# A change to a kernel

A Trainium2 kernel in raw Bass. Each change is traced through the code before it is run; then its result is given, and at the end why.

## The inputs

From the reference program:

~~~python
kernel_name = 'mk_dlrm_tower_d1_rec_r8_d11b2b'
~~~

The reference program's inputs, by name, type and shape:

~~~text
dense_ctx: float32 [512, 16]
ids: int32 [512, 32]
tbl_0: float32 [1000, 16]
tbl_1: float32 [1000, 16]
tbl_2: float32 [1250, 16]
tbl_3: float32 [125000, 16]
tbl_4: float32 [1000, 16]
tbl_5: float32 [125000, 16]
tbl_6: float32 [1250, 16]
tbl_7: float32 [125000, 16]
tbl_8: float32 [1000, 16]
tbl_9: float32 [125000, 16]
tbl_10: float32 [125000, 16]
tbl_11: float32 [125000, 16]
tbl_12: float32 [125000, 16]
tbl_13: float32 [12500, 16]
tbl_14: float32 [125000, 16]
tbl_15: float32 [1000, 16]
tbl_16: float32 [12500, 16]
tbl_17: float32 [1000, 16]
tbl_18: float32 [1000, 16]
tbl_19: float32 [1250, 16]
tbl_20: float32 [1000, 16]
tbl_21: float32 [1000, 16]
tbl_22: float32 [1250, 16]
tbl_23: float32 [1000, 16]
tbl_24: float32 [1250, 16]
tbl_25: float32 [1000, 16]
tbl_26: float32 [1250, 16]
tbl_27: float32 [12500, 16]
tbl_28: float32 [1000, 16]
tbl_29: float32 [12500, 16]
tbl_30: float32 [12500, 16]
tbl_31: float32 [12500, 16]
W_top1: float32 [208, 512]
b_top1: float32 [512]
W_top2: float32 [512, 256]
b_top2: float32 [256]
W_top3: float32 [256, 1]
L0_rec_W0: float32 [32, 32, 64]
L0_rec_W1: float32 [32, 64, 64]
L0_rec_W2: float32 [32, 64, 64]
~~~

## The kernel

This version passes the check below.

~~~python
from contextlib import ExitStack
import concourse.bass as bass
from concourse import mybir
F32 = mybir.dt.float32
I32 = mybir.dt.int32
ALU = mybir.AluOpType
ACT = mybir.ActivationFunctionType
AX = mybir.AxisListType
BATCH, FIELDS, DIM = 512, 32, 16
HID = 64
P = 128
TILES = BATCH // P
ROW = DIM * P
CH = 512
PC = 2 * CH
PAIRS = 2 * TILES
KT = FIELDS * HID // P
UNIT = 2
UNITS = KT // UNIT
DENSE = 16
TOP1, TOP2 = 512, 256
M1, M2 = TOP1 // P, TOP2 // P
A_STEP, B_STEP, B_LEFT = 2, 1, 5
L0_TILES = ((0, 1), (2,), (4, 5))
L0_HALVED = (0, 4)
L0_COLS = 6
WRAP = A_STEP * 15 + B_STEP * 7 + KT
X0ROWS = A_STEP * 15 + B_LEFT * 7 + 1
W0_COLS = A_STEP * 15 + B_STEP * 7 + L0_COLS
NU = 14
ZR = 4
PZR = 2
HOT = ((18, 20, 22, 24), (0, 26), (2,), (1,), (25,), (17, 19, 21, 23))
HP, HOT_C = 125, 10
HOT_TABLES = [t for group in HOT for t in group]
COLD = [t for t in range(FIELDS) if t not in HOT_TABLES]
EVEN_GROUPS = sum(group[0] % 2 == 0 for group in HOT)
def hot_place(t):
    return 2 * DIM * (t % 8 // 2), t // 8, t % 2
assert all(t % 2 == (n >= EVEN_GROUPS) for n, group in enumerate(HOT) for t in group)
assert all(len({hot_place(t)[0] for t in group}) == len(group) for group in HOT)
POOL_AT = {(1, 0): (), (2, 0): (3, 6)}
for _p in range(1, PAIRS):
    POOL_AT[1, _p] = (2, 5) if _p < 5 else (2, 5, 7)
    POOL_AT[2, _p] = (3, 6) if _p < 5 else (3, 5, 7)
GATHERS = {(1, 0): 6, (2, 0): 6, (1, 1): 8, (2, 1): 8, (1, 2): 8, (2, 2): 7, (1, 3): 8, (2, 3): 7, (1, 4): 6}
assert sum(GATHERS.values()) == 2 * FIELDS
TRANSPOSE_AT, DENSE_AT, MLP3_AT = 5, 4, 1
class Job:
    def __init__(self, number, layer, pair):
        self.number, self.layer, self.pair = number, layer, pair
        self.bank = number % 2
        self.units = []
class Unit:
    def __init__(self, pos, tiles, on_pool, index, contracted):
        self.pos, self.tiles, self.on_pool, self.index, self.contracted = pos, tiles, on_pool, index, contracted
def plan():
    order = [(0, 0)]
    for p in range(PAIRS):
        order.append((1, p))
        if p + 1 < PAIRS:
            order.append((0, p + 1))
        order.append((2, p))
    jobs, made, contracted = {}, {True: 0, False: 0}, 0
    for number, (layer, p) in enumerate(order):
        job = jobs[layer, p] = Job(number, layer, p)
        tiles = L0_TILES if layer == 0 else [(UNIT * u, UNIT * u + 1) for u in range(UNITS)]
        for pos, ts in enumerate(tiles):
            on_pool = layer > 0 and pos in POOL_AT[layer, p]
            contracted += 1
            job.units.append(Unit(pos, ts, on_pool, made[on_pool], contracted))
            made[on_pool] += 1
        job.end = contracted
    return jobs
JOBS = plan()
ORDER = sorted(JOBS.values(), key=lambda j: j.number)
CONTRACTED = {(u.on_pool, u.index): u.contracted for j in ORDER for u in j.units}
def slot_of(p, u):
    return (UNITS * p + u) % NU
def loads_of(p, u):
    return 16 * UNIT * ((UNITS * p + u) // NU + 1)
def program(nc, dense_ctx, ids, tables, w_top1, b_top1, w_top2, b_top2, w_top3, w0, w1, w2, out):
    ctx = ExitStack()
    with ctx:
        def sb(name, shape, dt=F32):
            return ctx.enter_context(nc.sbuf_tensor(name, shape, dt))
        def sem(name):
            return ctx.enter_context(nc.semaphore(name))
        x0_dram = nc.dram_tensor("x0_dram", (TILES, X0ROWS, ROW), F32)
        w0_a = nc.dram_tensor("w0_a", (X0ROWS, W0_COLS, HID), F32)
        w0_b = nc.dram_tensor("w0_b", (X0ROWS, W0_COLS, HID), F32)
        w_h = [nc.dram_tensor(f"w_h{n}", (HID, WRAP, HID), F32) for n in range(2)]
        idx = sb("idx", [P, TILES, FIELDS], I32)
        emb = sb("emb", [P, 2, FIELDS * DIM])
        dctx = sb("dctx", [P, TILES, DENSE])
        ident = sb("ident", [P, P])
        x0t = sb("x0t", [P, 4, P])
        left = sb("left", [P, PC])
        ring = sb("ring", [P, NU, UNIT, PC])
        z = sb("z", [P, ZR, UNIT, PC])
        pz = sb("pz", [P, PZR, UNIT, PC])
        xdup = sb("xdup", [P, 2, PC])
        xs = sb("xs", [P, 2, CH])
        zp = sb("zp", [P, 3, 2, P])
        zin = sb("zin", [P, 3, P])
        dense_t = sb("dense_t", [DENSE, P])
        h1 = sb("h1", [P, M1, P])
        h2 = sb("h2", [P, M2, P])
        yrow = sb("yrow", [1, P])
        w0s = sb("w0s", [P, L0_COLS, HID])
        wl = sb("wl", [P, 2, KT, HID])
        wt1 = sb("wt1", [P, 3, TOP1])
        wt1d = sb("wt1d", [DENSE, TOP1])
        wt2 = sb("wt2", [P, M1, TOP2])
        wt3 = sb("wt3", [P, M2])
        bt1 = sb("bt1", [P, M1])
        bt2 = sb("bt2", [P, M2])
        w0_parts = pz[:, 1, 0, 0:2 * L0_COLS * HID].rearrange("p (s t k) -> p s t k", s=2, k=HID)
        ring_flat = ring.rearrange("p s t c -> p (s t c)")
        used = 0
        def borrow(words):
            nonlocal used
            used += words
            assert used <= NU * UNIT * PC
            return ring_flat[0:HP, used - words:used]
        used += P * FIELDS
        ids_bc = ring_flat[:, 0:used].bitcast(I32).rearrange("p (b t) -> p b t", t=FIELDS)
        row_no = borrow(2 * HOT_C).bitcast(I32).rearrange("p (k c) -> p k c", k=2)
        hot_c = {t: tables[t].shape[0] // HP for t in HOT_TABLES}
        assert all(tables[t].shape[0] == HP * c and c <= HOT_C for t, c in hot_c.items())
        hot_sizes = sorted(set(hot_c.values()))
        assert len(hot_sizes) <= 2
        hot_rows = {t: borrow(c * DIM).rearrange("p (c d) -> p c d", d=DIM) for t, c in hot_c.items()}
        odd_words = sum(c for t, c in hot_c.items() if t % 2) * 2 * DIM
        hot_odd = borrow(odd_words).rearrange("p (c d) -> p c d", d=2 * DIM)
        odd_at = {}
        for t in HOT_TABLES:
            if t % 2:
                odd_at[t] = sum(hot_c[u] for u in odd_at)
        onehot = {t: borrow(c * P).rearrange("p (c b) -> p c b", b=P) for t, c in hot_c.items()}
        y_ps = ctx.enter_context(nc.psum_tensor("y_ps", [P, 2, CH], F32))
        x_ps = ctx.enter_context(nc.psum_tensor("x_ps", [P, 2, PC], F32))
        t_ps = ctx.enter_context(nc.psum_tensor("t_ps", [P, 4, P], F32))
        m_ps = ctx.enter_context(nc.psum_tensor("m_ps", [P, 4, P], F32))
        hot_ps = [m_ps[:, :, :], y_ps[:, 1, :].rearrange("p (q b) -> p q b", b=P)]
        ids_loaded = sem("ids_loaded")
        dctx_loaded = sem("dctx_loaded")
        ids_spread = sem("ids_spread")
        hot_loaded = [sem(f"hot_loaded{n}") for n in range(len(HOT))]
        hot_zeroed = sem("hot_zeroed")
        numbered = sem("numbered")
        onehot_made = sem("onehot_made")
        hot_mm = sem("hot_mm")
        hot_shifted = sem("hot_shifted")
        hot_copied = sem("hot_copied")
        hot_summed = sem("hot_summed")
        gathered = [sem(f"gathered{n}") for n in range(2)]
        x0_transposed = sem("x0_transposed")
        x0t_ready = sem("x0t_ready")
        x0_stored = sem("x0_stored")
        left_loaded = sem("left_loaded")
        unit_loaded = [sem(f"unit_loaded{n}") for n in range(NU)]
        z_made = sem("z_made")
        pz_made = sem("pz_made")
        contracted = sem("contracted")
        x_ready = sem("x_ready")
        xdup_ready = sem("xdup_ready")
        xs_ready = sem("xs_ready")
        dsum_done = sem("dsum_done")
        zin_ready = sem("zin_ready")
        h1_mm = sem("h1_mm")
        h1_ready = sem("h1_ready")
        h2_mm = sem("h2_mm")
        h2_ready = sem("h2_ready")
        y_mm = sem("y_mm")
        y_copied = sem("y_copied")
        y_stored = sem("y_stored")
        dense_transposed = sem("dense_transposed")
        dense_ready = sem("dense_ready")
        ident_zeroed = sem("ident_zeroed")
        ident_ready = sem("ident_ready")
        w0_copied = sem("w0_copied")
        w0_loaded = sem("w0_loaded")
        w0_summed = sem("w0_summed")
        w_copied = sem("w_copied")
        w_loaded = sem("w_loaded")
        wt_loaded = sem("wt_loaded")
        STORES = 3
        block = ctx.enter_context(nc.Block())
        @block.sync
        def _(sp):
            def load_left(p):
                sp.dma_start(left[:, :], bass.AP(x0_dram, (p // 2) * X0ROWS * ROW + p % 2 * PC,
                                                 [[A_STEP * ROW, 16], [B_LEFT * ROW, 8], [1, PC]])).then_inc(left_loaded, 16)
            def load_unit(p, u):
                slot = slot_of(p, u)
                for j in range(UNIT):
                    sp.dma_start(ring[:, slot, j, :],
                                 bass.AP(x0_dram, ((p // 2) * X0ROWS + UNIT * u + j) * ROW + p % 2 * PC,
                                         [[A_STEP * ROW, 16], [B_STEP * ROW, 8], [1, PC]])).then_inc(unit_loaded[slot], 16)
            sp.dma_start(idx[:, :, :], bass.AP(ids.tensor, 0, [[FIELDS, P], [P * FIELDS, TILES], [1, FIELDS]])).then_inc(ids_loaded, 16)
            sp.dma_start(ids_bc, bass.AP(ids.tensor, 0, [[0, P], [FIELDS, P], [1, FIELDS]])).then_inc(ids_spread, 16)
            for n, group in enumerate(HOT):
                for t in group:
                    sp.dma_start(hot_rows[t], tables[t].rearrange("(p c) d -> p c d", p=HP)).then_inc(hot_loaded[n], 16)
            for c in range(2):
                sp.dma_start(wt1[HID * c:HID * (c + 1), :, :], w_top1[0:3 * HID, :].rearrange("(l k) n -> k l n", l=3)).then_inc(wt_loaded, 16)
            sp.dma_start(wt1d[:, :], w_top1[3 * HID:3 * HID + DENSE, :]).then_inc(wt_loaded, 16)
            sp.dma_start(wt2[:, :, :], w_top2.rearrange("(t p) n -> p t n", p=P)).then_inc(wt_loaded, 16)
            with nc.allow_non_contiguous_dma(reason="a few hundred words, once"):
                sp.dma_start(wt3[:, :], w_top3.rearrange("(t p) o -> p (t o)", p=P)).then_inc(wt_loaded, 16)
                sp.dma_start(bt1[:, :], b_top1.rearrange("(t p) -> p t", p=P)).then_inc(wt_loaded, 16)
                sp.dma_start(bt2[:, :], b_top2.rearrange("(t p) -> p t", p=P)).then_inc(wt_loaded, 16)
            sp.dma_start(dctx[:, :, :], dense_ctx.rearrange("(t p) n -> p t n", p=P)).then_inc(dctx_loaded, 16)
            sp.wait_ge(w0_copied, 10 * 16)
            for s, w in enumerate((w0_a, w0_b)):
                sp.dma_start(w0_parts[:, s, :, :],
                             bass.AP(w, 0, [[A_STEP * (W0_COLS + 1) * HID, 16], [(B_LEFT * W0_COLS + B_STEP) * HID, 8], [1, L0_COLS * HID]])).then_inc(w0_loaded, 16)
            sp.wait_ge(w_copied, 4 * 16)
            for n in range(2):
                for up in range(2):
                    sp.dma_start(wl[HID * up:HID * (up + 1), n, :, :],
                                 bass.AP(w_h[n], 8 * A_STEP * up * HID, [[(8 * WRAP + A_STEP) * HID, 8], [(WRAP + B_STEP) * HID, 8], [1, KT * HID]])).then_inc(w_loaded, 16)
            for p in range(PAIRS):
                if p % 2 == 0:
                    sp.wait_ge(x0_stored, 16 * STORES * (p // 2 + 1))
                if p > 0:
                    sp.wait_ge(z_made, JOBS[0, p - 1].units[-1].index + 1)
                load_left(p)
                for u in range(UNITS):
                    before = UNITS * p + u - NU
                    if before >= 0:
                        old = JOBS[2, before // UNITS].units[before % UNITS]
                        if old.on_pool:
                            sp.wait_ge(pz_made, old.index + 1)
                        else:
                            sp.wait_ge(z_made, old.index + 1)
                    load_unit(p, u)
            sp.wait_ge(y_stored, 16 * TILES)
        @block.gpsimd
        def _(pool):
            pool.memset(ident[:, :], 0.0).then_inc(ident_zeroed, 1)
            pool.wait_ge(ident_zeroed, 1)
            pool.affine_select(out=ident[:, :], in_=ident[:, :], compare_op=ALU.not_equal, fill=1.0,
                               base=0, pattern=[[-1, P]], channel_multiplier=1).then_inc(ident_ready, 1)
            for k, c in enumerate(hot_sizes):
                pool.iota(row_no[:, k, 0:c], pattern=[[1, c]], base=0, channel_multiplier=c).then_inc(numbered, 1)
            def gather(tile, ts):
                for t in ts:
                    pool.indirect_dma_start(out=emb[:, tile % 2, DIM * t:DIM * (t + 1)], out_offset=None, in_=tables[t],
                                            in_offset=bass.IndirectOffsetOnAxis(ap=idx[:, tile, t:t + 1], axis=0)).then_inc(gathered[tile % 2], 16)
            pool.wait_ge(hot_zeroed, 1)
            pool.wait_ge(ids_loaded, 16)
            gather(0, COLD)
            gather(1, range(FIELDS))
            at = 0
            for p in range(PAIRS):
                for layer in (1, 2):
                    job = JOBS[layer, p]
                    for unit in job.units:
                        if not unit.on_pool:
                            continue
                        pool.wait_ge(xdup_ready, 2 * p + layer)
                        slot = slot_of(p, unit.pos)
                        pool.wait_ge(unit_loaded[slot], loads_of(p, unit.pos))
                        if unit.index >= PZR:
                            pool.wait_ge(contracted, CONTRACTED[True, unit.index - PZR])
                        pool.tensor_tensor(out=pz[:, unit.index % PZR, :, :],
                                           in0=xdup[:, layer - 1, None, :].broadcast_to([P, UNIT, PC]),
                                           in1=ring[:, slot, :, :], op=ALU.mult).then_inc(pz_made, 1)
                    for _ in range(GATHERS.get((layer, p), 0)):
                        tile, t = 2 + at // FIELDS, at % FIELDS
                        if t == 0:
                            pool.wait_ge(x0_transposed, tile - 1)
                        gather(tile, (t,))
                        at += 1
        @block.vector
        def _(dve):
            def l0(p):
                dve.wait_ge(left_loaded, 16 * (p + 1))
                for unit in JOBS[0, p].units:
                    first, n = unit.tiles[0], len(unit.tiles)
                    slot = slot_of(p, first // UNIT)
                    dve.wait_ge(unit_loaded[slot], loads_of(p, first // UNIT))
                    if unit.index >= ZR:
                        dve.wait_ge(contracted, CONTRACTED[False, unit.index - ZR])
                    dve.tensor_tensor(out=z[:, unit.index % ZR, 0:n, :], in0=left[:, None, :].broadcast_to([P, n, PC]),
                                      in1=ring[:, slot, 0:n, :], op=ALU.mult).then_inc(z_made, 1)
            def layer_units(layer, p, hooks):
                dve.wait_ge(x_ready, 2 * p + layer)
                n = 0
                for unit in JOBS[layer, p].units:
                    if unit.on_pool:
                        continue
                    slot = slot_of(p, unit.pos)
                    dve.wait_ge(unit_loaded[slot], loads_of(p, unit.pos))
                    if unit.index >= ZR:
                        dve.wait_ge(contracted, CONTRACTED[False, unit.index - ZR])
                    dve.tensor_tensor(out=z[:, unit.index % ZR, :, :],
                                      in0=x_ps[:, layer - 1, None, :].broadcast_to([P, UNIT, PC]),
                                      in1=ring[:, slot, :, :], op=ALU.mult).then_inc(z_made, 1)
                    n += 1
                    if n in hooks:
                        hooks[n]()
            def sums(layer, p):
                number = JOBS[layer, p].number
                dve.wait_ge(xs_ready, number + 1)
                dve.tensor_reduce(out=zp[:, layer, p % 2, :], in_=xs[:, number % 2, :].rearrange("p (d b) -> p b d", b=P),
                                  op=ALU.add, axis=AX.X).then_inc(dsum_done, 1)
                if p % 2 == 1:
                    dve.wait_ge(dsum_done, number + 1)
                    if p > 1:
                        dve.wait_ge(h1_mm, p // 2)
                    dve.tensor_tensor(out=zin[:, layer, :], in0=zp[:, layer, 0, :], in1=zp[:, layer, 1, :], op=ALU.add).then_inc(zin_ready, 1)
            for area in (emb[:, 0, :], hot_odd, hot_ps[0], hot_ps[1]):
                dve.memset(area, 0.0).then_inc(hot_zeroed, 1)
            dve.wait_ge(numbered, len(hot_sizes))
            dve.wait_ge(ids_spread, 16)
            for t in HOT_TABLES:
                k, c = hot_sizes.index(hot_c[t]), hot_c[t]
                dve.tensor_tensor(out=onehot[t], in0=ids_bc[0:HP, None, :, t].broadcast_to([HP, c, P]),
                                  in1=row_no[:, k, 0:c, None].broadcast_to([HP, c, P]), op=ALU.is_equal).then_inc(onehot_made, 1)
            dve.wait_ge(w0_loaded, 2 * 16)
            dve.tensor_tensor(out=w0s[:, :, :], in0=w0_parts[:, 0, :, :], in1=w0_parts[:, 1, :, :], op=ALU.add).then_inc(w0_summed, 1)
            dve.wait_ge(w0_summed, 1)
            for c in L0_HALVED:
                dve.tensor_scalar_mul(w0s[:, c, :], w0s[:, c, :], 0.5).then_inc(w0_summed, 1)
            dve.wait_ge(hot_mm, len(HOT))
            dve.wait_ge(hot_copied, 1)
            dve.tensor_tensor(out=x0t[:, :, :], in0=x0t[:, :, :], in1=hot_ps[1], op=ALU.add).then_inc(hot_summed, 1)
            dve.wait_ge(hot_summed, 1)
            dve.wait_ge(x0_transposed, 1)
            dve.tensor_tensor(out=x0t[:, :, :], in0=x0t[:, :, :], in1=t_ps[:, :, :], op=ALU.add).then_inc(x0t_ready, 1)
            l0(0)
            for p in range(PAIRS):
                layer_units(1, p, {3: lambda: sums(2, p - 1) if p else sums(0, 0)})
                if p + 1 < PAIRS:
                    l0(p + 1)
                    layer_units(2, p, {2: lambda: sums(1, p), 5: lambda: sums(0, p + 1)})
                else:
                    layer_units(2, p, {2: lambda: sums(1, p)})
                    sums(2, p)
        @block.scalar
        def _(act):
            def spread(bank, src):
                for dst, done in ((x_ps, x_ready), (xdup, xdup_ready)):
                    for c in range(2):
                        for half in range(2):
                            op = act.activation(dst[HID * half:HID * (half + 1), src, CH * c:CH * (c + 1)],
                                                y_ps[HID * c:HID * (c + 1), bank, :], ACT.Relu)
                    op.then_inc(done, 1)
            def evac(layer, p):
                job = JOBS[layer, p]
                act.wait_ge(contracted, job.end)
                if layer < 2:
                    spread(job.bank, layer)
                if job.number >= 2:
                    act.wait_ge(dsum_done, job.number - 1)
                act.activation(xs[:, job.number % 2, :], y_ps[:, job.bank, :], ACT.Relu).then_inc(xs_ready, 1)
            def store_x0(tile):
                act.wait_ge(x0t_ready, tile + 1)
                base = tile * X0ROWS * ROW
                for row in (0, FIELDS):
                    act.dma_start(bass.AP(x0_dram, base + row * ROW, [[P, P], [8 * ROW, 4], [1, P]]), x0t[:, :, :]).then_inc(x0_stored, 16)
                rest = X0ROWS - 2 * FIELDS
                act.dma_start(bass.AP(x0_dram, base + 2 * FIELDS * ROW, [[P, rest * DIM], [1, P]]), x0t[0:rest * DIM, 0, :]).then_inc(x0_stored, 16)
            def copy_x0(tile):
                act.wait_ge(x0_transposed, tile + 1)
                act.wait_ge(x0_stored, 16 * STORES * tile)
                act.activation(x0t[:, :, :], t_ps[:, :, :], ACT.Copy).then_inc(x0t_ready, 1)
            def top1(n):
                act.wait_ge(h1_mm, n)
                for m in range(M1):
                    op = act.activation(h1[:, m, :], m_ps[:, m, :], ACT.Relu, bias=bt1[:, m:m + 1])
                op.then_inc(h1_ready, 1)
            def top2(n):
                act.wait_ge(h2_mm, n)
                for m in range(M2):
                    op = act.activation(h2[:, m, :], m_ps[:, m, :], ACT.Relu, bias=bt2[:, m:m + 1])
                op.then_inc(h2_ready, 1)
            def top3(n):
                act.wait_ge(y_mm, n)
                if n > 1:
                    act.wait_ge(y_stored, 16 * (n - 1))
                act.activation(yrow[:, :], m_ps[0:1, 0, :], ACT.Copy).then_inc(y_copied, 1)
                act.wait_ge(y_copied, n)
                act.dma_start(out[P * (n - 1):P * n, :].rearrange("b o -> o b"), yrow[:, :]).then_inc(y_stored, 16)
            wrap, rest = W0_COLS - FIELDS, X0ROWS - 2 * FIELDS
            pitch = W0_COLS * HID
            for at, n in ((0, FIELDS), (FIELDS, wrap)):
                act.dma_start(bass.AP(w0_a, at * HID, [[pitch, FIELDS], [FIELDS * pitch, 2], [1, n * HID]]),
                              bass.AP(w0.tensor, 0, [[FIELDS * HID, FIELDS], [0, 2], [1, n * HID]])).then_inc(w0_copied, 16)
                act.dma_start(bass.AP(w0_a, 2 * FIELDS * pitch + at * HID, [[pitch, rest], [1, n * HID]]),
                              bass.AP(w0.tensor, 0, [[FIELDS * HID, rest], [1, n * HID]])).then_inc(w0_copied, 16)
                for row, m in ((0, FIELDS), (FIELDS, FIELDS), (2 * FIELDS, rest)):
                    act.dma_start(bass.AP(w0_b, row * pitch + at * HID, [[pitch, m], [HID, n], [1, HID]]),
                                  bass.AP(w0.tensor, 0, [[HID, m], [FIELDS * HID, n], [1, HID]])).then_inc(w0_copied, 16)
            for n, w in enumerate((w1, w2)):
                for at, rows in ((0, FIELDS), (FIELDS, WRAP - FIELDS)):
                    act.dma_start(bass.AP(w_h[n], at * HID, [[WRAP * HID, HID], [HID, rows], [1, HID]]),
                                  bass.AP(w.tensor, 0, [[HID, HID], [HID * HID, rows], [1, HID]])).then_inc(w_copied, 16)
            act.wait_ge(hot_zeroed, 2)
            for n, group in enumerate(HOT):
                act.wait_ge(hot_loaded[n], 16 * len(group))
                for t in group:
                    if t % 2:
                        act.activation(hot_odd[:, odd_at[t]:odd_at[t] + hot_c[t], DIM:2 * DIM], hot_rows[t], ACT.Copy).then_inc(hot_shifted, 1)
            act.wait_ge(hot_mm, EVEN_GROUPS)
            act.activation(x0t[:, :, :], hot_ps[0], ACT.Copy).then_inc(hot_copied, 1)
            store_x0(0)
            act.wait_ge(wt_loaded, 7 * 16)
            evac(0, 0)
            for p in range(PAIRS):
                t = p // 2
                evac(1, p)
                if p % 2 == 0 and t > 0:
                    top1(t)
                if p % 2 == 1 and t > 0:
                    top2(t)
                if p + 1 < PAIRS:
                    evac(0, p + 1)
                if p % 2 == 1 and t > 0:
                    top3(t)
                if p % 2 == 0 and t + 1 < TILES:
                    copy_x0(t + 1)
                    store_x0(t + 1)
                evac(2, p)
                if p % 2 == 0:
                    act.wait_ge(dense_transposed, t + 1)
                    if t > 0:
                        act.wait_ge(h1_mm, t)
                    act.activation(dense_t[:, :], m_ps[0:DENSE, 1, :], ACT.Copy).then_inc(dense_ready, 1)
            top1(TILES)
            top2(TILES)
            top3(TILES)
        @block.tensor
        def _(pe):
            def tile_mms(bank, weights, products, start, stop):
                for c in range(2):
                    op = pe.matmul(y_ps[HID * c:HID * (c + 1), bank, :], weights, products[:, CH * c:CH * (c + 1)],
                                   start=start, stop=stop)
                return op
            def keep_warm(n):
                for _ in range(n):
                    pe.matmul(x_ps[:, 0, 0:CH], wl[:, 1, 0:2, :].rearrange("p t k -> p (t k)"), wl[:, 0, 0:CH // HID, :], start=True, stop=True)
            def transposes(tile):
                pe.wait_ge(gathered[tile % 2], 16 * (len(COLD) if tile == 0 else FIELDS * (tile // 2 + 1) - (FIELDS - len(COLD)) * (tile % 2 == 0)))
                pe.wait_ge(x0t_ready, tile)
                for q in range(4):
                    op = pe.transpose(t_ps[:, q, :], emb[:, tile % 2, P * q:P * (q + 1)], ident[:, :])
                op.then_inc(x0_transposed, 1)
            def job(layer, p, middle={}):
                j = JOBS[layer, p]
                if j.number >= 2:
                    pe.wait_ge(xs_ready, j.number - 1)
                for unit in j.units:
                    if unit.pos in middle:
                        middle[unit.pos]()
                    if unit.on_pool:
                        pe.wait_ge(pz_made, unit.index + 1)
                        src = pz[:, unit.index % PZR, :, :]
                    else:
                        pe.wait_ge(z_made, unit.index + 1)
                        src = z[:, unit.index % ZR, :, :]
                    for k, c in enumerate(unit.tiles):
                        weights = w0s[:, c, :] if layer == 0 else wl[:, layer - 1, c, :]
                        op = tile_mms(j.bank, weights, src[:, k, :], unit.pos == 0 and k == 0,
                                      unit is j.units[-1] and k == len(unit.tiles) - 1)
                    op.then_inc(contracted, 1)
            def mlp1_begin(n):
                pe.wait_ge(y_copied, n - 1)
                pe.wait_ge(zin_ready, 3 * n - 1)
                pe.wait_ge(dense_ready, n)
                for m in range(M1):
                    cols = slice(P * m, P * (m + 1))
                    pe.matmul(m_ps[:, m, :], wt1d[:, cols], dense_t[:, :], start=m == 0, stop=False, skip_group_check=True)
                    for lay in range(2):
                        pe.matmul(m_ps[:, m, :], wt1[:, lay, cols], zin[:, lay, :], start=False, stop=False, skip_group_check=True)
            def mlp1_end(n):
                pe.wait_ge(zin_ready, 3 * n)
                for m in range(M1):
                    op = pe.matmul(m_ps[:, m, :], wt1[:, 2, P * m:P * (m + 1)], zin[:, 2, :], start=False, stop=True, skip_group_check=True)
                op.then_inc(h1_mm, 1)
            def mlp1(n):
                pe.wait_ge(zin_ready, 3 * n)
                pe.wait_ge(dense_ready, n)
                for m in range(M1):
                    cols = slice(P * m, P * (m + 1))
                    for lay in range(3):
                        pe.matmul(m_ps[:, m, :], wt1[:, lay, cols], zin[:, lay, :], start=lay == 0, stop=False)
                    op = pe.matmul(m_ps[:, m, :], wt1d[:, cols], dense_t[:, :], start=False, stop=True)
                op.then_inc(h1_mm, 1)
            def mlp2(n, dense):
                pe.wait_ge(h1_ready, n)
                pe.wait_ge(dense_ready, dense)
                for m in range(M2):
                    for t in range(M1):
                        op = pe.matmul(m_ps[:, m, :], wt2[:, t, P * m:P * (m + 1)], h1[:, t, :], start=t == 0, stop=t == M1 - 1)
                op.then_inc(h2_mm, 1)
            def mlp3(n):
                pe.wait_ge(h2_ready, n)
                for t in range(M2):
                    op = pe.matmul(m_ps[0:1, 0, :], wt3[:, t:t + 1], h2[:, t, :], start=t == 0, stop=t == M2 - 1)
                op.then_inc(y_mm, 1)
            def dense(t):
                pe.wait_ge(dctx_loaded, 16)
                if t > 0:
                    pe.wait_ge(h1_ready, t)
                pe.transpose(m_ps[0:DENSE, 1, :], dctx[:, t, :], ident[:, :]).then_inc(dense_transposed, 1)
            pe.wait_ge(ident_ready, 1)
            pe.wait_ge(hot_zeroed, 4)
            done = odd = 0
            for n, group in enumerate(HOT):
                done += len(group)
                odd += sum(t % 2 for t in group)
                pe.wait_ge(hot_loaded[n], 16 * len(group))
                if odd:
                    pe.wait_ge(hot_shifted, odd)
                pe.wait_ge(onehot_made, done)
                for c in range(HOT_C):
                    for t in group:
                        if c < hot_c[t]:
                            row, q, upper = hot_place(t)
                            rows = hot_odd[:, odd_at[t] + c, :] if upper else hot_rows[t][:, c, :]
                            width = 2 * DIM if upper else DIM
                            op = pe.matmul(hot_ps[upper][row:row + width, q, :], rows, onehot[t][:, c, :], start=c == 0, stop=c == hot_c[t] - 1)
                op.then_inc(hot_mm, 1)
            pe.wait_ge(w_loaded, 4 * 16)
            transposes(0)
            keep_warm(6)
            pe.wait_ge(w0_summed, 1 + len(L0_HALVED))
            job(0, 0)
            pe.wait_ge(wt_loaded, 7 * 16)
            for p in range(PAIRS):
                t = p // 2
                if p % 2 == 0:
                    job(1, p)
                    if t > 0:
                        mlp1(t)
                    job(0, p + 1)
                    job(2, p, {TRANSPOSE_AT: lambda: transposes(t + 1)} if t + 1 < TILES else {})
                else:
                    job(1, p, {DENSE_AT: lambda: dense(t)})
                    if t > 0:
                        mlp2(t, t + 1)
                    if p + 1 < PAIRS:
                        job(0, p + 1)
                    job(2, p, {MLP3_AT: lambda: mlp3(t)} if t > 0 else {})
            mlp1_begin(TILES)
            mlp1_end(TILES)
            keep_warm(1)
            mlp2(TILES, TILES)
            mlp3(TILES)
def kernel(**inputs):
    import numpy as np
    import concourse.bacc as bacc
    from concourse.bass_utils import run_bass_kernel_spmd
    nc = bacc.Bacc("TRN2", target_bir_lowering=False, num_devices=1, dynamic_dma_scratch_size=8192)
    arrays, args = {}, {}
    for name, value in inputs.items():
        a = np.ascontiguousarray(value)
        arrays[f"in_{name}"] = a
        args[name] = nc.dram_tensor(f"in_{name}", a.shape, mybir.dt.from_np(a.dtype), kind="ExternalInput").ap()
    out = nc.dram_tensor("out_0", (BATCH, 1), F32, kind="ExternalOutput").ap()
    program(nc, args["dense_ctx"], args["ids"], [args[f"tbl_{t}"] for t in range(FIELDS)],
            args["W_top1"], args["b_top1"], args["W_top2"], args["b_top2"], args["W_top3"],
            args["L0_rec_W0"], args["L0_rec_W1"], args["L0_rec_W2"], out)
    return run_bass_kernel_spmd(nc, [arrays], core_ids=[0]).results[0]["out_0"]
~~~

## The check

Each version is built for the chip and then run in the instruction-level simulator with its race detector on. The run must end, and the outputs must be finite and agree with the reference within bounds. A version can fail by a data race, a semaphore race, a deadlock, NaN or inf, wrong values, a read of memory that it has not written, or a refusal by the build. The simulator fills memory that was never written with NaN and refuses most reads of bytes that still belong to an earlier tile.

## Change 1, to the kernel above

~~~diff
--- before.py
+++ after.py
@@ -46,34 +46,54 @@
 GATHERS = {(1, 0): 6, (2, 0): 6, (1, 1): 8, (2, 1): 8, (1, 2): 8, (2, 2): 7, (1, 3): 8, (2, 3): 7, (1, 4): 6}
 assert sum(GATHERS.values()) == 2 * FIELDS
 TRANSPOSE_AT, DENSE_AT, MLP3_AT = 5, 4, 1
+LATE = 4
 class Job:
-    def __init__(self, number, layer, pair):
-        self.number, self.layer, self.pair = number, layer, pair
-        self.bank = number % 2
-        self.units = []
+    def __init__(self, layer, pair):
+        self.layer, self.pair, self.units, self.number = layer, pair, [], 3 * PAIRS
+        self.spread = 0 if layer == 1 and pair == PAIRS - 1 else layer
 class Unit:
     def __init__(self, pos, tiles, on_pool, index, contracted):
         self.pos, self.tiles, self.on_pool, self.index, self.contracted = pos, tiles, on_pool, index, contracted
+def segments():
+    yield 0, 0, 0, len(L0_TILES)
+    for p in range(PAIRS - 2):
+        yield 1, p, 0, UNITS
+        yield 0, p + 1, 0, len(L0_TILES)
+        yield 2, p, 0, UNITS
+    p = PAIRS - 2
+    yield 1, p, 0, UNITS
+    yield 0, p + 1, 0, len(L0_TILES)
+    yield 2, p, 0, LATE
+    yield 1, p + 1, 0, UNITS
+    yield 2, p, LATE, UNITS
+    yield 2, p + 1, 0, UNITS
 def plan():
-    order = [(0, 0)]
-    for p in range(PAIRS):
-        order.append((1, p))
-        if p + 1 < PAIRS:
-            order.append((0, p + 1))
-        order.append((2, p))
-    jobs, made, contracted = {}, {True: 0, False: 0}, 0
-    for number, (layer, p) in enumerate(order):
-        job = jobs[layer, p] = Job(number, layer, p)
+    jobs, made, contracted, ended = {}, {True: 0, False: 0}, 0, []
+    bank_of_last = [None, None]
+    for layer, p, lo, hi in segments():
+        if lo == 0:
+            job = jobs[layer, p] = Job(layer, p)
+            job.bank = min((0, 1), key=lambda b: -1 if bank_of_last[b] is None else bank_of_last[b].number)
+            job.after = bank_of_last[job.bank]
+            bank_of_last[job.bank] = job
+        job = jobs[layer, p]
         tiles = L0_TILES if layer == 0 else [(UNIT * u, UNIT * u + 1) for u in range(UNITS)]
-        for pos, ts in enumerate(tiles):
+        for pos in range(lo, hi):
             on_pool = layer > 0 and pos in POOL_AT[layer, p]
             contracted += 1
-            job.units.append(Unit(pos, ts, on_pool, made[on_pool], contracted))
+            job.units.append(Unit(pos, tiles[pos], on_pool, made[on_pool], contracted))
             made[on_pool] += 1
-        job.end = contracted
+        if hi == len(tiles):
+            job.end, job.number = contracted, len(ended)
+            ended.append(job)
+    n = 0
+    for job in ended:
+        n += job.layer < 2
+        job.spreads = n
     return jobs
 JOBS = plan()
 ORDER = sorted(JOBS.values(), key=lambda j: j.number)
+SEGMENTS = list(segments())
 CONTRACTED = {(u.on_pool, u.index): u.contracted for j in ORDER for u in j.units}
 def slot_of(p, u):
     return (UNITS * p + u) % NU
@@ -254,21 +274,21 @@
             gather(0, COLD)
             gather(1, range(FIELDS))
             at = 0
-            for p in range(PAIRS):
-                for layer in (1, 2):
-                    job = JOBS[layer, p]
-                    for unit in job.units:
+            for layer, p, lo, hi in SEGMENTS:
+                if layer > 0:
+                    source = JOBS[layer - 1, p]
+                    for unit in JOBS[layer, p].units[lo:hi]:
                         if not unit.on_pool:
                             continue
-                        pool.wait_ge(xdup_ready, 2 * p + layer)
+                        pool.wait_ge(xdup_ready, source.spreads)
                         slot = slot_of(p, unit.pos)
                         pool.wait_ge(unit_loaded[slot], loads_of(p, unit.pos))
                         if unit.index >= PZR:
                             pool.wait_ge(contracted, CONTRACTED[True, unit.index - PZR])
                         pool.tensor_tensor(out=pz[:, unit.index % PZR, :, :],
-                                           in0=xdup[:, layer - 1, None, :].broadcast_to([P, UNIT, PC]),
+                                           in0=xdup[:, source.spread, None, :].broadcast_to([P, UNIT, PC]),
                                            in1=ring[:, slot, :, :], op=ALU.mult).then_inc(pz_made, 1)
-                    for _ in range(GATHERS.get((layer, p), 0)):
+                    for _ in range(GATHERS.get((layer, p), 0) if hi == UNITS else 0):
                         tile, t = 2 + at // FIELDS, at % FIELDS
                         if t == 0:
                             pool.wait_ge(x0_transposed, tile - 1)
@@ -286,10 +306,11 @@
                         dve.wait_ge(contracted, CONTRACTED[False, unit.index - ZR])
                     dve.tensor_tensor(out=z[:, unit.index % ZR, 0:n, :], in0=left[:, None, :].broadcast_to([P, n, PC]),
                                       in1=ring[:, slot, 0:n, :], op=ALU.mult).then_inc(z_made, 1)
-            def layer_units(layer, p, hooks):
-                dve.wait_ge(x_ready, 2 * p + layer)
+            def layer_units(layer, p, lo=0, hi=UNITS, hooks={}):
+                source = JOBS[layer - 1, p]
+                dve.wait_ge(x_ready, source.spreads)
                 n = 0
-                for unit in JOBS[layer, p].units:
+                for unit in JOBS[layer, p].units[lo:hi]:
                     if unit.on_pool:
                         continue
                     slot = slot_of(p, unit.pos)
@@ -297,11 +318,11 @@
                     if unit.index >= ZR:
                         dve.wait_ge(contracted, CONTRACTED[False, unit.index - ZR])
                     dve.tensor_tensor(out=z[:, unit.index % ZR, :, :],
-                                      in0=x_ps[:, layer - 1, None, :].broadcast_to([P, UNIT, PC]),
+                                      in0=x_ps[:, source.spread, None, :].broadcast_to([P, UNIT, PC]),
                                       in1=ring[:, slot, :, :], op=ALU.mult).then_inc(z_made, 1)
                     n += 1
-                    if n in hooks:
-                        hooks[n]()
+                    for job in hooks.get(n, ()):
+                        sums(*job)
             def sums(layer, p):
                 number = JOBS[layer, p].number
                 dve.wait_ge(xs_ready, number + 1)
@@ -332,28 +353,32 @@
             dve.wait_ge(x0_transposed, 1)
             dve.tensor_tensor(out=x0t[:, :, :], in0=x0t[:, :, :], in1=t_ps[:, :, :], op=ALU.add).then_inc(x0t_ready, 1)
             l0(0)
-            for p in range(PAIRS):
-                layer_units(1, p, {3: lambda: sums(2, p - 1) if p else sums(0, 0)})
-                if p + 1 < PAIRS:
-                    l0(p + 1)
-                    layer_units(2, p, {2: lambda: sums(1, p), 5: lambda: sums(0, p + 1)})
-                else:
-                    layer_units(2, p, {2: lambda: sums(1, p)})
-                    sums(2, p)
+            for p in range(PAIRS - 2):
+                layer_units(1, p, hooks={3: [(2, p - 1) if p else (0, 0)]})
+                l0(p + 1)
+                layer_units(2, p, hooks={2: [(1, p)], 5: [(0, p + 1)]})
+            p = PAIRS - 2
+            layer_units(1, p, hooks={3: [(2, p - 1)]})
+            l0(p + 1)
+            layer_units(2, p, 0, LATE, hooks={2: [(1, p)]})
+            layer_units(1, p + 1, hooks={2: [(0, p + 1)]})
+            layer_units(2, p, LATE, UNITS)
+            layer_units(2, p + 1, hooks={1: [(1, p + 1)], 2: [(2, p)]})
+            sums(2, p + 1)
         @block.scalar
         def _(act):
-            def spread(bank, src):
+            def spread(bank, place):
                 for dst, done in ((x_ps, x_ready), (xdup, xdup_ready)):
                     for c in range(2):
                         for half in range(2):
-                            op = act.activation(dst[HID * half:HID * (half + 1), src, CH * c:CH * (c + 1)],
+                            op = act.activation(dst[HID * half:HID * (half + 1), place, CH * c:CH * (c + 1)],
                                                 y_ps[HID * c:HID * (c + 1), bank, :], ACT.Relu)
                     op.then_inc(done, 1)
             def evac(layer, p):
                 job = JOBS[layer, p]
                 act.wait_ge(contracted, job.end)
                 if layer < 2:
-                    spread(job.bank, layer)
+                    spread(job.bank, job.spread)
                 if job.number >= 2:
                     act.wait_ge(dsum_done, job.number - 1)
                 act.activation(xs[:, job.number % 2, :], y_ps[:, job.bank, :], ACT.Relu).then_inc(xs_ready, 1)
@@ -409,16 +434,20 @@
             act.activation(x0t[:, :, :], hot_ps[0], ACT.Copy).then_inc(hot_copied, 1)
             store_x0(0)
             act.wait_ge(wt_loaded, 7 * 16)
+            def dense(t):
+                act.wait_ge(dense_transposed, t + 1)
+                if t > 0:
+                    act.wait_ge(h1_mm, t)
+                act.activation(dense_t[:, :], m_ps[0:DENSE, 1, :], ACT.Copy).then_inc(dense_ready, 1)
             evac(0, 0)
-            for p in range(PAIRS):
+            for p in range(PAIRS - 2):
                 t = p // 2
                 evac(1, p)
                 if p % 2 == 0 and t > 0:
                     top1(t)
                 if p % 2 == 1 and t > 0:
                     top2(t)
-                if p + 1 < PAIRS:
-                    evac(0, p + 1)
+                evac(0, p + 1)
                 if p % 2 == 1 and t > 0:
                     top3(t)
                 if p % 2 == 0 and t + 1 < TILES:
@@ -426,10 +455,17 @@
                     store_x0(t + 1)
                 evac(2, p)
                 if p % 2 == 0:
-                    act.wait_ge(dense_transposed, t + 1)
-                    if t > 0:
-                        act.wait_ge(h1_mm, t)
-                    act.activation(dense_t[:, :], m_ps[0:DENSE, 1, :], ACT.Copy).then_inc(dense_ready, 1)
+                    dense(t)
+            p, t = PAIRS - 2, TILES - 1
+            evac(1, p)
+            top1(t)
+            evac(0, p + 1)
+            dense(t)
+            evac(1, p + 1)
+            evac(2, p)
+            top2(t)
+            top3(t)
+            evac(2, p + 1)
             top1(TILES)
             top2(TILES)
             top3(TILES)
@@ -449,11 +485,11 @@
                 for q in range(4):
                     op = pe.transpose(t_ps[:, q, :], emb[:, tile % 2, P * q:P * (q + 1)], ident[:, :])
                 op.then_inc(x0_transposed, 1)
-            def job(layer, p, middle={}):
+            def job(layer, p, lo=0, hi=UNITS, middle={}):
                 j = JOBS[layer, p]
-                if j.number >= 2:
-                    pe.wait_ge(xs_ready, j.number - 1)
-                for unit in j.units:
+                if lo == 0 and j.after:
+                    pe.wait_ge(xs_ready, j.after.number + 1)
+                for unit in j.units[lo:hi]:
                     if unit.pos in middle:
                         middle[unit.pos]()
                     if unit.on_pool:
@@ -531,21 +567,29 @@
             pe.wait_ge(w0_summed, 1 + len(L0_HALVED))
             job(0, 0)
             pe.wait_ge(wt_loaded, 7 * 16)
-            for p in range(PAIRS):
+            for p in range(PAIRS - 2):
                 t = p // 2
                 if p % 2 == 0:
                     job(1, p)
                     if t > 0:
                         mlp1(t)
                     job(0, p + 1)
-                    job(2, p, {TRANSPOSE_AT: lambda: transposes(t + 1)} if t + 1 < TILES else {})
+                    job(2, p, middle={TRANSPOSE_AT: lambda: transposes(t + 1)})
                 else:
-                    job(1, p, {DENSE_AT: lambda: dense(t)})
+                    job(1, p, middle={DENSE_AT: lambda: dense(t)})
                     if t > 0:
                         mlp2(t, t + 1)
-                    if p + 1 < PAIRS:
-                        job(0, p + 1)
-                    job(2, p, {MLP3_AT: lambda: mlp3(t)} if t > 0 else {})
+                    job(0, p + 1)
+                    job(2, p, middle={MLP3_AT: lambda: mlp3(t)} if t > 0 else {})
+            p, t = PAIRS - 2, TILES - 1
+            job(1, p)
+            mlp1(t)
+            job(0, p + 1)
+            job(2, p, 0, LATE)
+            job(1, p + 1, middle={DENSE_AT: lambda: dense(t)})
+            job(2, p, LATE, UNITS)
+            mlp2(t, t + 1)
+            job(2, p + 1, middle={MLP3_AT: lambda: mlp3(t)})
             mlp1_begin(TILES)
             mlp1_end(TILES)
             keep_warm(1)
~~~

### Trace

1. The diff, in order.
 - Planning: `LATE = 4`, `segments()`, and a `plan()` that cuts job (2,6) in two around (1,7). It sets `bank`, `after`, `number`, `spread` and `spreads`.
 - Pool: walks `SEGMENTS`, waits on `source.spreads`, reads `xdup[:, source.spread]`, and gathers only when `hi == UNITS`.
 - DVE: `layer_units` gets `lo`/`hi` and hook lists; `x_ps` is indexed by `source.spread`; the last two pairs are written out.
 - ACT: `spread(bank, place)`, a `dense(t)` helper, and a rewritten tail order.
 - PE: `job` waits on `j.after.number + 1` and takes slices; the tail is rewritten. No buffer changes size.

2. Plan by hand. PAIRS = 8, UNITS = 8, TILES = 4. Numbers are given at completion: (0,0)=0; for p ≤ 5, (1,p)=3p+1, (0,p+1)=3p+2, (2,p)=3p+3, so (2,5)=18. Tail: (1,6)=19, (0,7)=20, (1,7)=21, (2,6)=22, (2,7)=23.
 Banks: (0,0) takes 0 and (1,0) takes 1 (still None, keyed -1); then they alternate, so (1,6) is in bank 1 and (0,7) in bank 0. (2,6) compares 20 with 19 and takes bank 1, `after`=(1,6). Its provisional number is 24, so (1,7) compares 20 with 24 and takes bank 0, `after`=(0,7). (2,7) compares 21 with 22 and takes bank 0, `after`=(1,7). The two open groups sit in different banks.
 `spreads`: (0,p)=2p+1 and (1,p)=2p+2, up to (1,7)=16. These equal the old `2 * p + layer`.

3. Do all engines produce and consume units in index order? `made` and `contracted` count along `segments()`. DVE issues (1,6), l0(7), (2,6)[0:4], (1,7), (2,6)[4:8], (2,7); Pool walks `SEGMENTS`; PE issues the same order. `z_made`, `pz_made` and `contracted` counts therefore mean what the indices say. `units[lo:hi]` matches positions because units are appended in position order; for layer 0 the slice 0:8 gives its three units. `unit is j.units[-1]` gives `stop` only at pos 7, and `start` only at pos 0, so the resumed half keeps accumulating in bank 1.

4. PSUM reuse of `y_ps`. PE waits `pe.wait_ge(xs_ready, j.after.number + 1)`: (2,6) waits 20, (1,7) waits 21, (2,7) waits 22. ACT evacuates (1,6), (0,7), (1,7), (2,6), (2,7), producing the 20th to 24th `xs_ready`, in number order. The spread reads precede the `xs` activation on ACT, whose queue the Trainium skill (PSUM page) calls strict FIFO. While evac(1,7) reads bank 0, PE's late (2,6) writes bank 1. While evac(2,6) reads bank 1, PE's (2,7) writes bank 0. No collision.

5. The moved spread: (1,7) writes place 0, not 1. Could it overwrite live data? Place 0 held (0,7), read by the DVE and Pool units of (1,7). evac(1,7) waits `contracted` ≥ (1,7).end, which PE reaches only after every `z_made`/`pz_made` of that job. The late (2,6) units read place 1, holding (1,6), and nobody writes it again. (2,7) waits 16 and reads place 0. Each place of `x_ps` is 4 KiB, two full banks, so ACT writing place 0 while DVE reads place 1 touches different banks. This closes for `xdup` also.

6. `keep_warm(1)` writes `x_ps[:, 0, 0:CH]`, and (2,7) now reads place 0. It follows `job(2, 7)`, which waited each of that job's `z_made`, and `mlp1_end(4)`, which waited `zin_ready` 12. The DVE reads are complete by then.

7. Input ring: can 16 live units in 14 slots deadlock? Pair 7's units are 56 to 63. `before` for u = 6 and 7 is 48 and 49, namely (2,6) units 0 and 1, both DVE units in the early segment. So DVE reads them before it begins (1,7), and SP can then load slots 6 and 7. Units 56 to 61 wait for (2,5) units 2 to 7. The late (2,6) units 52 to 55 stay in slots 10 to 13, while pair 7 fills 0 to 7. Nothing is overwritten, and `LATE` = 4 exceeds the two needed. No reader waits for an older count of slot 6 or 7 after the reload.

8. Sums order and `xs`. DVE hooks: (1,6) at 3 runs (2,5); (2,6)[0:4] has DVE positions 0, 1, 2, so hook 2 runs (1,6); (1,7) has five DVE units, hook 2 runs (0,7); (2,7) hooks 1 and 2 run (1,7) and (2,6); then (2,7). Numbers 18 to 23 come in order. Earlier, (2,5) has five DVE units, so its hook at 5 still fires. evac(n) waits `dsum_done` ≥ n-1, which covers the previous user of `xs[:, n % 2]`. `zp[:, 2, 0]` from (2,6) is made before sums(2,7), with `dsum_done` waited. `zin_ready` 10, 11, 12 are layers 0, 1, 2, matching `mlp1_begin` at 11.

9. Does the ACT tail cycle with PE? ACT: evac(1,6), top1(3), evac(0,7), dense(3), evac(1,7), evac(2,6), top2(3), top3(3), evac(2,7).
 - top1(3) needs mlp1(3), which needs `zin_ready` 9 from sums(2,5) in DVE's (1,6); its `xs_ready` 19 was given earlier.
 - dense(3) needs PE at pos 4 of (1,7). That needs positions 0 to 3; DVE needs `x_ready` 15 and sums(0,7) needs `xs_ready` 21 plus `h1_mm` 3, all from earlier steps. PE's dense waits `h1_ready` 3, already given.
 - evac(1,7) needs `dsum_done` 20, sums(1,6); evac(2,6) needs 21, sums(0,7). Both are issued before those points. DVE's late (2,6) needs only `x_ready` 14.
 - top2(3) needs mlp2(3,4), whose `dense_ready` 4 precedes. PE's mlp3 at pos 1 of (2,7) needs top2, which does not need (2,7).
 - top3(3) needs mlp3; evac(2,7) needs `dsum_done` 22, sums(1,7), which waits only `xs_ready` 22. No cycle.

10. `m_ps` and its neighbours. dense(3) on PE follows `h1_ready` 3, so top1(3) has read the bank. mlp2(3,4) waits `dense_ready` 4, after ACT's read. mlp3 waits `h2_ready` 3, and `mlp1_begin(4)` waits `y_copied` 3. ACT's dense(3) waits `h1_mm` 3 before overwriting `dense_t`. `zin` for pair 7 waits `h1_mm` 3. Every pair of engines is ordered.

11. Pool gathers: entries end at (1,4), whose segment has `hi` = 8, so order and total are unchanged. `pz` reuse waits `CONTRACTED[True, index - 2]`, computed in the new order. The loops dropping `t + 1 < TILES` only see t = 0, 1, 2. `middle` is now passed by keyword everywhere. No new operand shape or engine appears.

12. Weighing: no fault remains. The riskiest access is the write of (1,7)'s spread into place 0; `act.wait_ge(contracted, job.end)` closes it for old readers, and `source.spreads` for new ones. The ring, which cannot hold two pairs, is next, closed by units 0 and 1 of (2,6) lying before `LATE`. The forecast is that this version runs to the end with the same values.

Verdict before the run: it passes the check (chance of passing: 95 in 100).

### Result

The version passed the check. It also gave the right result on a Trainium2 chip.

## Why change 1 passed

A near version failed with a data race:

~~~text
RaceCondition: Single-core race (core 0)
READ(zp) without proper synchronization with prior op WRITE(zp) which is DVE instruction #168, but this READ is only synchronized with DVE instructions through #166.
Prior Instruction I-1245 : DVE TensorReduce wait:S[xs_ready]>=22 out=[dt.float32@zp_set+384:[[768, 128], [1, 128]]] in=[dt.float32@xs_set+512:[[1024, 128], [1, 128], [128, 4]]] op=AluOpType.add axis=AxisListType.X  update:S[dsum_done]++1
Current Instruction I-1248 : DVE TensorTensor wait:S[h1_mm]>=3 out=[dt.float32@zin_set+128:[[384, 128], [1, 128]]] in=[dt.float32@zp_set+256:[[768, 128], [1, 128]], dt.float32@zp_set+384:[[768, 128], [1, 128]]] op=AluOpType.add  update:S[zin_ready]++1
~~~

From that version to this one:

~~~diff
--- before.py
+++ after.py
@@ -364,5 +364,5 @@
             layer_units(1, p + 1, hooks={2: [(0, p + 1)]})
             layer_units(2, p, LATE, UNITS)
-            layer_units(2, p + 1, hooks={1: [(2, p)], 2: [(1, p + 1)]})
+            layer_units(2, p + 1, hooks={1: [(1, p + 1)], 2: [(2, p)]})
             sums(2, p + 1)
         @block.scalar
~~~

One place that breaks easily is the DVE's tail, because `sums` identifies its own reduce only by a count. It waits `dve.wait_ge(dsum_done, number + 1)` before adding the two halves of `zp`. That is sound only if the reduces issue in job-number order.

In the tail (1,7) is number 21 and (2,6) is number 22. The line `layer_units(2, p + 1, hooks={1: [(1, p + 1)], 2: [(2, p)]})` keeps that order: the reduce for (1,7) makes the 22nd `dsum_done`, exactly the value awaited.

The near version swapped the two entries. The reduce for (2,6) then made the 22nd increment and that for (1,7) the 23rd, so `sums(1, 7)` waited for 22 and was released by the wrong reduce. The message shows it: I-1245 waits `xs_ready` at 22 and writes `zp_set+384`, which is `zp[:, 1, 1]`. I-1248 reads those bytes, but is synchronized only through #166 rather than #168.

The rule is in the code and the message. The Trainium skill's VectorE page adds that the engine's drain does not make a same-engine read-after-write safe.

The split job is kept right by separate banks and by `pe.wait_ge(xs_ready, j.after.number + 1)`.

The trace in hindsight. The forecast was right. Step 8 decided it: it ran the hooks by hand and found "Numbers 18 to 23 come in order", which is what the near version breaks. Recounted, the sums run (2,5), (1,6), (0,7), (1,7), (2,6), (2,7), so each `dsum_done` count matches its number plus one.

Step 9 is false where it says "DVE's late (2,6) needs only `x_ready` 14". Those units also wait on `unit_loaded` and on `contracted` for `z` slots. The loads and earlier units they need do not depend on the late half, so no cycle follows. Step 9 is also false where it says that sums(1,7) "waits only `xs_ready` 22": the DVE reaches that reduce only after `x_ready` 16 and the first unit of (2,7), and `sums(1, 7)` then waits on `dsum_done` 22 and `h1_mm` 3. None of these depends on `evac(2, 7)`, so again no cycle follows.

The pass settles the doubts over the ring and the tail order in the simulator. No step rested on left-out lines.

To carry over. When a change reorders or interleaves jobs whose waits are counts derived from a job number, list every producer's increments in the new issue order and check that no count can be reached before the instruction the reader needs has completed, even on one VectorE queue.
